# A change to a kernel

A Trainium2 kernel in raw Bass. Each change is traced through the code before it is run; then its result is given, and at the end why.

## The inputs

The reference program's inputs, by name, type and shape:

~~~text
L0_attn_x: float32 [8, 512, 256]
L0_attn_Wq: float32 [256, 256]
L0_attn_bq: float32 [256]
L0_attn_Wk: float32 [256, 256]
L0_attn_bk: float32 [256]
L0_attn_Wv: float32 [256, 256]
L0_attn_bv: float32 [256]
L0_attn_Wo: float32 [256, 256]
L0_attn_bo: float32 [256]
L0_ffn_expert_embeddings: float32 [8, 256]
L0_ffn_first_linear: float32 [8, 512, 256]
L0_ffn_second_linear: float32 [8, 256, 512]
L0_c: float32 [8, 256]
L0_wmod: float32 [256, 1536]
~~~

## The kernel

This version passes the check below. Parts that the changes do not touch are left out, as marked.

~~~python
from collections import namedtuple
from contextlib import ExitStack
import concourse.bass as bass
from concourse import mybir
F32 = mybir.dt.float32
F32R = mybir.dt.float32r
BF16 = mybir.dt.bfloat16
I32 = mybir.dt.int32
U32 = mybir.dt.uint32
ALU = mybir.AluOpType
ACT = mybir.ActivationFunctionType
AX = mybir.AxisListType
P = 128
BATCH, SEQ, D = 8, 512, 256
HEADS, HD = 16, 16
KH = D // P
# ... lines 17 to 19 left out
GROUPS = P // ROWS32
# ... lines 21 to 30 left out
MODS = 6
SA, CA, GA, SB, CB, GB = range(MODS)
Batch = namedtuple("Batch", "n h p")
def batch(h, p):
    return Batch(2 * h + p, h, p)
def full(ap):
    return ap.bitcast(F32)
def wait(eng, sem, value):
    if isinstance(value, int) and value <= 0:
        return
    eng.wait_ge(sem, value)
def steps(eng, step):
    last = BATCH // 2
# ... lines 44 to 53 left out
def adaln_kernel(nc, x, wqT, wkT, wvT, woT, biases, bo, embT, w1T, w2T, cT, wmod, out):
# ... lines 55 to 63 left out
    with ctx:
        def sb(name, shape, dt=F32):
# ... lines 66 to 73 stand in the diff
        neg_b = sb("neg_b", [P, 2, KH])
        bo_row = sb("bo_row", [1, D])
        ident = sb("ident", [P, P])
        same_head = sb("same_head", [P, P])
        head_sum = sb("head_sum", [P, KH, HEADS])
# ... lines 79 to 82 left out
        ones = sb("ones", [P, SEQ])
# ... lines 84 to 92 left out
        c_sb = sb("c_sb", [P, KH, BATCH])
        c_exp = sb("c_exp", [P, KH, BATCH])
        silu = sb("silu", [P, KH, BATCH])
        mod_T = sb("mod_T", [P, 4, KH, BATCH])
        bo_all = sb("bo_all", [P, D])
# ... lines 98 to 150 left out
        def first(name, shape, dt=F32):
            return first_ctx.enter_context(nc.sbuf_tensor(name, shape, dt))
        q_bd = [first(f"q_bd{p}", [P, KH, 2, SEQ]) for p in range(2)]
        kT = [first(f"kT{p}", [P, KH, SEQ]) for p in range(2)]
        h1T = first("h1T", [P, KH, SEQ])
        q_exp = first("q_exp", [P, KH, SEQ])
        k_exp = first("k_exp", [P, KH, SEQ])
        kcum = first("kcum", [P, KH, SEQ])
        rden = [first(f"rden{p}", [P, KH, SEQ]) for p in range(2)]
        sT = [first(f"sT{r}", [P, HEADS, P]) for r in range(2)]
        v_pad = [first(f"v_pad{p}", [P, TILES, HEADS // 2, 4, HD]) for p in range(2)]
# ... lines 162 to 168 stand in the diff
        def pair(name, shape, dt=F32):
            return [sb(f"{name}{q}", shape, dt) for q in range(2)]
# ... lines 171 to 173 left out
        xg = pair("xg", [P, SLOT_TILES, ROW])
        aside = pair("aside", [P, SLOT_TILES, EXPERTS + D])
# ... lines 176 to 182 stand in the diff
        mod_abs = flat[1][:, 0:2 * D].rearrange("b (m d) -> b m d", m=2)
        mod_sign = flat[1][:, 2 * D:4 * D].rearrange("b (m d) -> b m d", m=2)
        bv_wide = sT[1][:, HEADS - KH:HEADS, :]
        two = [ctx.enter_context(nc.psum_tensor(f"bank{i}", [P, 512], F32)) for i in range(2)]
        quad = ctx.enter_context(nc.psum_tensor("quad", [P, GROUPS, 512], F32))
        last2 = [ctx.enter_context(nc.psum_tensor(f"bank{i}", [P, 512], F32)) for i in (6, 7)]
        bank = two + [quad[:, r, :] for r in range(GROUPS)] + last2
        ring = bank[0:2]
# ... lines 191 to 204 stand in the diff
            gap_on e2_on small oh_on carry_on sum_on slot_on slots_on lists_on row_on
            tok_on list_ld back_ld gT_mm x_hi_on x_lo_on m1_mm in_hi_on in_lo_on aside_on w_hi_on w_lo_on w_ld m2_mm y_on scat
        """.split()
        S = {n: sem(n) for n in names}
# ... lines 209 to 231 left out
        def loads_of(e, q):
            return 16 * (e // 2 + 1) if isinstance(e, int) else (e + 2 - q) * 8
        def tok(t):
            return slice(t * P, (t + 1) * P)
        def wide(ap, shape):
# ... lines 237 to 254 stand in the diff
            def load_ga(b):
                wait(sp, S["wog_on"], KH * (b.n - 1))
                sp.dma_start(ga_all[b.p][:, :], mod_dram[b.n, GA * D:(GA + 1) * D].partition_broadcast(P))\
                    .then_inc(ga_in[b.p], 16)
            def load_mod(b):
                wait(sp, rows_out, 32 * (b.n - 1))
                sp.dma_start(mod_all[b.p][:, :, :].rearrange("p m d -> p (m d)"),
                             mod_dram[b.n, SB * D:MODS * D].partition_broadcast(P))\
                    .then_inc(mod_in[b.p], 16)
            def spread_den(b):
                sp.wait_ge(S["den_on"], b.n + 1)
                sp.dma_start(den_dram[b.n], den_sb[:, :]).then_inc(den_out, 16)
                sp.wait_ge(den_out, 16 * (b.n + 1))
                wait(sp, S["rden_on"], b.n)
                sp.dma_start(den_flat[:, :], den_dram[b.n].rearrange("h (g t) -> (h g) t", g=P // HEADS))\
                    .then_inc(den_in, 16)
            def spread_rden(b):
                sp.wait_ge(S["rden_on"], b.n + 1)
                sp.dma_start(rden_dram[b.n].rearrange("h (g t) -> (h g) t", g=P // HEADS), rden_flat[:, :])\
                    .then_inc(rden_out, 16)
                sp.wait_ge(rden_out, 16 * (b.n + 1))
# ... lines 276 to 279 left out
            def load_expert(e, q):
                wait(sp, S["w_lo_on"], 2 * (e - 1) - 1)
                wait(sp, S["gT_mm"], KH * (e - 1))
                sp.dma_start(w1_sb[q][:, :, :], w1T[e].rearrange("(k p) i -> p k i", p=P))\
                    .then_inc(w1_in[q], 16)
                wait(sp, S["w_lo_on"], 2 * (e - 1))
                sp.dma_start(w2_sb[q][:, :, :], w2T[e].rearrange("(k p) d -> p k d", p=P))\
                    .then_inc(w2_in[q], 16)
# ... lines 288 to 297 stand in the diff
                if front:
                    if isinstance(front.n, int) and front.n == 0:
                        wait(sp, S["gate_on"], 4)
                        sp.dma_start(mod_dram, mod_sb[:, :, :].rearrange("b m d -> b (m d)"))\
                            .then_inc(S["mod_out"], 16)
                        wait(sp, S["mod_out"], 16)
# ... lines 304 to 306 left out
                if not attend and route:
                    wait(sp, S["sc_on"], TILES * 2 * BATCH)
# ... lines 309 to 312 left out
                if route:
                    sp.wait_ge(S["row_on"], 2 * (route.n + 1))
                    sp.dma_start(row_tiles[route.n, :, :, 0:ROW_G], h2[:, :, :]).then_inc(rows_out, 16)
# ... lines 316 to 322 left out
            wait(sp, S["scat"], 16 * LISTS)
            for p in range(2):
                wait(sp, x1_out[p], 16 * BATCH // 2)
        @block.gpsimd
        def _(gp):
            gp.memset(ident[:, :], 0.0).then_inc(S["ident_on"], 1)
            gp.memset(causal[:, :, :], 1.0).then_inc(S["mask_on"], 1)
            gp.memset(same_head[:, :], 1.0).then_inc(S["mask_on"], 1)
            gp.memset(ones[:, :], 1.0).then_inc(S["const_on"], 1)
            gp.memset(neg_half[:, :], -0.5).then_inc(S["const_on"], 1)
# ... lines 333 to 357 left out
            def norm1(b):
                hold(gp, S["mean1"], TILES * (b.n + 1))
                hold(gp, S["xn_on"], TILES * b.n)
                base = 4 * b.n
                gp.tensor_scalar(var1[:, :], mv1[:, :, 1], EPS, None, ALU.add).then_inc(S["rstd1_on"], 1)
                gp.tensor_scalar(negm1[:, :], mv1[:, :, 0], -1.0, None, ALU.mult).then_inc(S["rstd1_on"], 1)
                gp.wait_ge(S["rstd1_on"], base + 2)
                gp.tensor_tensor(rstd1[:, :], var1[:, :], neg_half[:, :], ALU.pow).then_inc(S["rstd1_on"], 1)
                gp.wait_ge(S["rstd1_on"], base + 3)
                gp.tensor_tensor(shift1[:, :], negm1[:, :], rstd1[:, :], ALU.mult).then_inc(S["rstd1_on"], 1)
# ... lines 368 to 389 left out
            def norm2(b):
                hold(gp, S["mean2"], TILES * (b.n + 1))
                hold(gp, S["xhat_on"], TILES * b.n)
                gp.tensor_scalar(var2[:, :], mv2[:, :, 1], EPS, None, ALU.add).then_inc(S["rstd2_on"], 1)
                gp.tensor_scalar(negm2[:, :], mv2[:, :, 0], -1.0, None, ALU.mult).then_inc(S["rstd2_on"], 1)
# ... lines 395 to 397 left out
                gp.tensor_tensor(shift2[:, :], negm2[:, :], rstd2[:, :], ALU.mult).then_inc(S["rstd2_on"], 1)
            def row_h(b):
# ... lines 400 to 407 left out
                gp.tensor_tensor(h2[:, :, 0:D], h2[:, :, 0:D],
                                 mod_all[b.p][:, 0, :].unsqueeze(1).to_broadcast(shape), ALU.add)\
                    .then_inc(S["row_on"], 1)
            def step(early, front, attend, route):
                if attend:
                    x_and_bias(attend)
                if route:
# ... lines 415 to 425 stand in the diff
                wait(gp, S["gT_mm"], KH * (e - 1))
                wait(gp, S["aside_on"], e - 1)
                gp.tensor_copy(list_in[q][:, :], tok_i[:, 0, bass.ds(SLOT_TILES * e, SLOT_TILES)])\
# ... lines 429 to 449 left out
            wait(gp, rows_out, 32 * BATCH)
            for p in range(2):
                wait(gp, x1_out[p], 16 * BATCH // 2)
# ... lines 453 to 461 left out
                scatter(e, e % 2)
        @block.scalar
# ... lines 464 to 473 stand in the diff
                for t in range(TILES):
                    act.activation(xn[:, t, :], x_sb[b.p][:, t, :], ACT.Identity,
                                   bias=shift1[:, t:t + 1], scale=rstd1[:, t:t + 1]).then_inc(S["xn_on"], 1)
# ... lines 477 to 486 stand in the diff
            def exp_min(w, out, k, source, done, count):
                act.activation(out[:, k, :], source[:, :], ACT.Relu, bias=neg_b[:, w, k:k + 1],
                               scale=-1.0).then_inc(S[done], 1)
                act.wait_ge(S[done], count + 1)
                act.activation(out[:, k, :], out[:, k, :], ACT.Exp, scale=-1.0).then_inc(S[done], 1)
# ... lines 492 to 502 stand in the diff
                for s in range(2):
                    act.activation(q_bd[b.p][:, :, s, :], qT[b.p][:, :, :], ACT.Copy,
                                   scale=of_head[:, s:s + 1]).then_inc(S["q_bd_on"], 1)
            def front_v(b):
                for r in range(2):
                    act.wait_ge(S["v_mm"], 2 * b.n + r + 1)
                    for t in range(2):
                        act.activation(v_pad[b.p][:, 2 * r + t, :, 0:4:3, :],
                                       V_BANK[r][:, t * D:(t + 1) * D]
                                       .rearrange("p (a b c) -> p a b c", b=2, c=HD), ACT.Copy)\
                            .then_inc(S["v_on"], 1)
            def front_kt(b, r):
                act.wait_ge(S["kt_mm"], 2 * b.n + r + 1)
                n = 2 if r == 0 else TILES - 3
                act.activation(k_tok[b.p][:, 2 * r:2 * r + n, :],
                               KT_BANK[r][:, 0:n * D].rearrange("p (t d) -> p t d", d=D), ACT.Copy)\
                    .then_inc(S["k_tok_on"], 1)
# ... lines 520 to 526 stand in the diff
                wait(act, S["h2_on"], b.n)
                for t in range(TILES):
                    act.activation(xhat[:, t, :], x1[b.p][:, t, :], ACT.Identity,
                                   bias=shift2[:, t:t + 1], scale=rstd2[:, t:t + 1]).then_inc(S["xhat_on"], 1)
            def route_h(b):
                if isinstance(b.n, int) and b.n == 0:
                    wait(act, S["modT_on"], 2)
                for j, k in enumerate(RH_ORDER):
                    act.wait_ge(S["rh_mm"], KH * b.n + j + 1)
                    act.activation(h2T[:, k, :], RH_BANK[k][:, :], ACT.Identity,
                                   bias=mod_T[:, 2, k, bass.ds(b.n, 1)],
                                   scale=mod_T[:, 3, k, bass.ds(b.n, 1)]).then_inc(S["h2T_on"], 1)
            def route_e(b):
                act.wait_ge(S["gap_on"], b.n + 1)
                act.activation(e2[:, :], gap[:, :], ACT.Exp).then_inc(S["e2_on"], 1)
# ... lines 542 to 548 stand in the diff
                        wait(act, S["of_on"], 2)
                    front_h(front)
# ... lines 551 to 553 left out
                if route:
                    normalise_x1(route)
# ... lines 556 to 570 stand in the diff
                for k in range(KH):
                    act.wait_ge(S["gT_mm"], KH * e + k + 1)
                    act.activation(x_hi[q][:, k, :], bank[k][:, :], ACT.Copy)\
                        .then_inc(S["x_hi_on"], 1)
                wait(act, S["y_on"], SLOT_TILES * (e - 1))
                act.activation(aside[q][:, :, :], xg[q][:, :, ROW_W:ROW], ACT.Copy).then_inc(S["aside_on"], 1)
            def weights_hi(e, q):
                wait(act, S["m2_mm"], SLOT_TILES * (e - 1))
                wait(act, w1_in[q], loads_of(e, q))
                act.activation(w1_hi[q][:, :, :], w1_sb[q][:, :, :], ACT.Copy).then_inc(S["w_hi_on"], 1)
                wait(act, w2_in[q], loads_of(e, q))
                act.activation(w2_hi[q][:, :, :], w2_sb[q][:, :, :], ACT.Copy).then_inc(S["w_hi_on"], 1)
# ... lines 583 to 601 left out
        def _(pe):
            mm = nc.tensor.matmul
            pe.wait_ge(S["silu_on"], 3)
# ... lines 605 to 637 stand in the diff
                    wait(pe, S["k_tok_on"], 2 * b.n)
                elif not isinstance(b.n, int) or b.n >= 3:
                    wait(pe, S["lists_on"], b.n - 2)
                for t in range(TILES):
# ... lines 642 to 689 stand in the diff
                for t in range(2 if r == 0 else TILES - 3):
                    for k in range(KH):
                        last = nc.tensor.transpose(KT_BANK[r][:, t * D + k * P:t * D + (k + 1) * P],
                                                   kT[b.p][:, k, tok(2 * r + t)], ident[:, :])
                last.then_inc(S["kt_mm"], 1)
            def front_den(b):
# ... lines 696 to 708 stand in the diff
                            wait(pe, S["masked"], 2 * (TILES * b.n + t) - 1 + r // 2)
                        at = slice(ROWS32 * r, ROWS32 * (r + 1))
                        last = mm(quad[:, r, k * 2 * P:(k + 1) * 2 * P].rearrange("p (s i) -> p s i", s=2),
                                  kT[b.p][at, k, tok(t)], q_bd[b.p][at, k, :, tok(t)], start=True, stop=True)
                        if k == KH - 1 and r % 2 == 1:
                            last.then_inc(S["sc_on"], 1)
            def numerator(b, t):
                pe.wait_ge(S["masked"], 2 * (TILES * b.n + t + 1))
                wait(pe, S["x1_on"], TILES * b.n + t)
                if t == 0:
                    pe.wait_ge(S["v_on"], 4 * (b.n + 1))
                else:
                    wait(pe, S["state_on"], (TILES - 1) * b.n + t)
                    for k in range(KH):
                        mm(o_bank[:, k * P:(k + 1) * P], state[(t - 1) % 2][:, k, :],
                           qT[b.p][:, k, tok(t)], start=True, stop=False, skip_group_check=True)
# ... lines 725 to 728 left out
            def heads_of(b, t, k):
                for h in range(HPH):
# ... lines 731 to 733 left out
                    last = mm(o_bank[at:at + 32, k * P:(k + 1) * P], pair[:, 32 * (h % 2):32 * (h % 2) + 32],
                              sT[t % 2][:, 4 * (h // 2) + 2 * k + h % 2, :], start=(t == 0 and h % 2 == 0), stop=(h % 2 == 1),
                              skip_group_check=True)
                if k == KH - 1:
                    last.then_inc(S["oT_mm"], 1)
            def update_state(b, t):
                if t == 0:
                    pe.wait_ge(S["k_tok_on"], 2 * (b.n + 1))
                    pe.wait_ge(S["v_on"], 4 * (b.n + 1))
                wait(pe, S["state_on"], (TILES - 1) * b.n + t)
                for k in range(KH):
                    last = mm(kv_bank[:, k * P:(k + 1) * P].rearrange("p (a b c) -> p a b c", b=2, c=HD),
# ... lines 746 to 756 left out
            def route_h(b, k, front):
                if k == 1:
                    pe.wait_ge(S["xhat_on"], TILES * (b.n + 1))
                    if front:
                        pe.wait_ge(S["k_on"], KH * front.n + 1)
                    else:
                        wait(pe, S["lists_on"], b.n)
                elif front:
                    pe.wait_ge(S["q_on"], KH * (front.n + 1))
                else:
                    wait(pe, S["k_tok_on"], 2 * BATCH)
# ... lines 768 to 779 left out
            def route_counts(b, front):
                pe.wait_ge(S["oh_on"], b.n + 1)
                wait(pe, S["carry_on"], b.n)
                if front:
                    pe.wait_ge(S["k_tok_on"], 2 * front.n + 1)
# ... lines 785 to 794 left out
            def route_lists(b):
                pe.wait_ge(S["slots_on"], b.n + 1)
                for c in range(2 * TILES):
                    last = mm(LIST_BANK[:, 0:3 * LISTS], in_slot[:, c, :],
                              in_list[:, c, :, :].rearrange("p a l -> p (a l)"), start=(c == 0),
# ... lines 800 to 816 stand in the diff
                    scores(attend, 1)
                if front:
                    front_q(front, 0)
                if attend:
                    update_state(attend, 1)
                    numerator(attend, 0)
                    scores(attend, 2)
# ... lines 824 to 905 left out
        def _(dve):
            v = nc.vector
            v.memset(v_pad[0][:, :, :, :, :], 0.0).then_inc(S["zero_v"], 1)
            dve.wait_ge(S["c_neg"], 1)
            v.tensor_scalar(c_exp[:, :, :], c_exp[:, :, :], 1.0, None, ALU.add).then_inc(S["silu_on"], 1)
            dve.wait_ge(S["silu_on"], 1)
            v.reciprocal(c_exp[:, :, :], c_exp[:, :, :]).then_inc(S["silu_on"], 1)
            dve.wait_ge(S["silu_on"], 2)
            v.tensor_tensor(silu[:, :, :], c_sb[:, :, :], c_exp[:, :, :], ALU.mult).then_inc(S["silu_on"], 1)
            v.memset(v_pad[1][:, :, :, :, :], 0.0).then_inc(S["zero_v"], 1)
# ... lines 916 to 918 left out
            v.memset(head_sum[:, :, :], 0.0).then_inc(S["head_on"], 1)
            dve.wait_ge(S["mask_on"], 5)
            dve.wait_ge(S["const_on"], 8)
            v.tensor_copy(causal_bf[:, :], causal[:, 0, :])
            v.tensor_reduce(odd_head[:, :], same_head[:, :].rearrange("p (g s d) -> p g s d", s=2, d=HD)[:, :, 1, 0],
                            AX.X, ALU.add).then_inc(S["of_on"], 1)
            dve.wait_ge(S["of_on"], 1)
            v.tensor_copy(of_head[:, 1:2], odd_head[:, :])
            v.tensor_scalar(of_head[:, 0:1], odd_head[:, :], -1.0, 1.0, ALU.mult, ALU.add)\
                .then_inc(S["of_on"], 1)
            dve.wait_ge(S["head_on"], 1)
# ... lines 930 to 964 stand in the diff
                v.tensor_scalar(mod_sign[:, :, :], gates, 0.0, 2.0, ALU.is_ge, ALU.mult)\
                    .then_inc(S["gate_on"], 1)
                dve.wait_ge(S["gate_on"], 3)
                v.tensor_scalar(mod_abs[:, :, :], mod_abs[:, :, :], 0.25, None, ALU.max)\
                    .then_inc(S["bias_on"], 1)
# ... lines 970 to 987 stand in the diff
                    v.bn_stats(stat1[:, t, :], x_sb[b.p][:, t, :]).then_inc(S["stats1"], 1)
                hold(dve, S["stats1"], TILES * (b.n + 1))
                for t in range(TILES):
                    v.bn_aggr(mv1[:, t, :], stat1[:, t, :]).then_inc(S["mean1"], 1)
# ... lines 992 to 1002 stand in the diff
                dve.wait_ge(S["k_on"], KH * b.n + k + 1)
                wait(dve, S["den_mm"], b.n)
                v.tensor_tensor_scan(kcum[:, k, :], ones[:, :], kT[b.p][:, k, :], 0.0,
                                     ALU.mult, ALU.add).then_inc(S["kcum_on"], 1)
# ... lines 1007 to 1010 left out
            def normalise(b, t):
# ... lines 1012 to 1015 left out
                v.tensor_tensor(oT[t % 2][:, :, :], o_bank[:, 0:KH * P].rearrange("p (k i) -> p k i", k=KH),
                                rden[b.p][:, :, tok(t)], ALU.mult).then_inc(S["oT_on"], 1)
            def mask(b, t):
                if t == 0 and isinstance(b.n, int) and b.n == 0:
                    wait(dve, S["mod_out"], 16)
                wait(dve, S["oT_mm"], TILES * b.n + t - 1)
                for a in range(2):
                    dve.wait_ge(S["sc_on"], 2 * (TILES * b.n + t) + a + 1)
                    v.tensor_tensor(sT[t % 2][:, 8 * a:8 * (a + 1), :].rearrange("p (r s) i -> p r (s i)", s=2),
                                    quad[:, 2 * a:2 * a + 2, :].rearrange("p r (k c) -> p (r k) c", k=KH),
                                    causal[:, :, :].rearrange("p s i -> p (s i)").unsqueeze(1)
                                    .to_broadcast([P, 4, 2 * P]), ALU.mult).then_inc(S["masked"], 1)
# ... lines 1028 to 1046 left out
            def chain(b):
                done = [0]
# ... lines 1049 to 1092 left out
            def keep_carry(b):
# ... lines 1094 to 1098 left out
                v.tensor_tensor(carry[:, :], carry[:, :], tiles_sum[:, :], ALU.add).then_inc(S["carry_on"], 1)
            def route_slots(b, mark):
# ... lines 1101 to 1104 left out
                v.scalar_tensor_tensor(out=slot[:, :, :], in0=count, scalar=float(CAP), in1=slot[:, :, :],
                                       op0=ALU.is_le, op1=ALU.mult).then_inc(S["slot_on"], 1)
# ... lines 1107 to 1112 left out
            def route_places(b, mark):
# ... lines 1114 to 1128 left out
                for c in range(2 * TILES):
                    ins = v.tensor_scalar(in_slot[:, c, :], iota_128[:, :],
                                          part_f[:, 0, c // 2, c % 2:c % 2 + 1], None, ALU.is_equal)
                ins.then_inc(S["slots_on"], 1)
            def route_lists(b):
# ... lines 1134 to 1151 stand in the diff
                    q_max(front, 1)
                if attend:
                    mask(attend, 1)
                if front:
                    k_max(front, 0)
                    q_max(front, 0)
# ... lines 1158 to 1178 left out
                if route:
                    done, mark = chain(route)
# ... lines 1181 to 1283 left out
~~~

## The check

Each version is built for the chip and then run in the instruction-level simulator with its race detector on. The run must end, and the outputs must be finite and agree with the reference within bounds. A version can fail by a data race, a semaphore race, a deadlock, NaN or inf, wrong values, a read of memory that it has not written, or a refusal by the build. The simulator fills memory that was never written with NaN and refuses most reads of bytes that still belong to an earlier tile.

## Change 1, to the kernel above

~~~diff
--- before.py
+++ after.py
@@ -66,8 +66,7 @@
             return ctx.enter_context(nc.sbuf_tensor(name, shape, dt))
         def sem(name):
             return ctx.enter_context(nc.semaphore(name))
-        wo_sb = sb("wo_sb", [P, KH, D])
-        wqkv_hi, wqkv_lo = (sb(f"wqkv_{part}", [P, 3, KH, D], F32R) for part in ("hi", "lo"))
+        wq_sb, wk_sb, wv_sb, wo_sb = (sb(f"w{c}_sb", [P, KH, D]) for c in "qkvo")
         emb_sb = sb("emb_sb", [P, KH, EXPERTS])
         bias_in = sb("bias_in", [P, 3, KH])
         bias_p1 = sb("bias_p1", [P, 2, KH])
@@ -162,7 +161,6 @@
         qT = [first(f"qT{p}", [P, KH, SEQ]) for p in range(2)]
         k_tok = [first(f"k_tok{p}", [P, TILES - 1, D]) for p in range(2)]
         den_sb = first("den_sb", [HEADS, SEQ])
-        h1_hi, h1_lo = (first(f"h1_{part}", [P, KH, SEQ], F32R) for part in ("hi", "lo"))
         xhat = first("xhat", [P, TILES, D])
         qk = kcum
         first_ctx.close()
@@ -176,7 +174,6 @@
         x_hi, x_lo = pair("x_hi", [P, KH, CAP], F32R), pair("x_lo", [P, KH, CAP], F32R)
         in_hi, in_lo = pair("in_hi", [P, IB, CAP], F32R), pair("in_lo", [P, IB, CAP], F32R)
         y_sb = x1
-        wqkv_sb = [rden[j // 2][:, j % 2, :].rearrange("p (k d) -> p k d", k=KH) for j in range(3)]
         wmod_sb = [qT[0], qT[1], kT[0]]
         flat = [sT[r][0:BATCH, :, :].rearrange("b h i -> b (h i)") for r in range(2)]
         mod_sb = flat[0][:, 0:MODS * D].rearrange("b (m d) -> b m d", m=MODS)
@@ -191,14 +188,22 @@
         kv_bank = last2[0]
         o_bank = last2[1]
         Q_ORDER, RH_ORDER = (1, 0), (1, 0)
-        Q_BANK, K_BANK, RH_BANK = (ring[0], ring[0]), (ring[1], ring[1]), (ring[0], ring[1])
-        V_BANK, KT_BANK = (ring[1], ring[0]), (ring[1], ring[0])
-        DEN_BANK, LOGIT_BANK, COUNT_BANK, LIST_BANK = ring[0], ring[0], ring[1], ring[1]
+        RH_BANK, V_BANK, KT_BANK = (ring[0], ring[1]), (ring[1], ring[0]), (ring[1], ring[0])
+        LOGIT_BANK, COUNT_BANK, LIST_BANK = ring[0], ring[1], ring[1]
+        MOD_BANK = (bank[4], bank[6], bank[7])
+        def is_first(b):
+            return isinstance(b.n, int) and b.n == 0
+        def q_bank(b, k):
+            return bank[2 + k] if is_first(b) else ring[0]
+        def k_bank(b, k):
+            return bank[4 + k] if is_first(b) else ring[1]
+        def den_bank(b):
+            return bank[2] if is_first(b) else ring[0]
         names = """
-            w_in c_in mod_out ident_on mask_on const_on of_on zero_v c_neg silu_on mod_mm
+            w_in wo_in c_in mod_out ident_on mask_on const_on of_on zero_v c_neg silu_on mod_mm
             mod_ev gate_on mod_t modT_on bias_on bvw_on bo_mm bo_on
             stats1 mean1 rstd1_on xn_on h_mm q_mm k_mm v_mm kt_mm den_mm
-            h1T_on h1_hi_on h1_lo_on qkv_hi_on qkv_lo_on q_expd q_on k_expd k_on v_on k_tok_on
+            h1T_on q_expd q_on k_expd k_on v_on k_tok_on
             kcum_on qk_on den_on rden_on head_on
             q_bd_on sc_on masked oT_mm oT_on kv_mm state_on wo_mm wog_on bog_on xb_on x1_on
             stats2 mean2 rstd2_on xhat_on h2_on rh_mm lg_mm count_mm list_mm h2T_on logits_on top_on topi_on
@@ -237,18 +242,20 @@
             return ap.to_broadcast(shape)
         @block.sync
         def _(sp):
-            sp.dma_start(c_sb[:, :, :], cT.rearrange("(k p) b -> p k b", p=P)).then_inc(S["c_in"], 16)
-            for j in range(3):
+            def load_wmod(j):
                 sp.dma_start(wmod_sb[j][:, :, :],
                              wmod[:, j * 2 * D:(j + 1) * 2 * D].rearrange("(k p) m -> p k m", p=P))\
                     .then_inc(wmod_in[j], 16)
+            sp.dma_start(c_sb[:, :, :], cT.rearrange("(k p) b -> p k b", p=P)).then_inc(S["c_in"], 16)
+            load_wmod(0)
             def load_weights():
-                loads = [(wqkv_sb[0], wqT), (wqkv_sb[1], wkT), (wqkv_sb[2], wvT), (wo_sb[:, :, :], woT),
-                         (emb_sb[:, :, :], embT)]
-                for to, of in loads:
-                    sp.dma_start(to, of.rearrange("(k p) m -> p k m", p=P)).then_inc(S["w_in"], 16)
                 sp.dma_start(bias_in[:, :, :], biases).then_inc(S["w_in"], 16)
-                sp.dma_start(bo_row[:, :], bo.rearrange("(a d) -> a d", a=1)).then_inc(S["w_in"], 16)
+                for to, of in ((wq_sb, wqT), (wk_sb, wkT), (wv_sb, wvT)):
+                    sp.dma_start(to[:, :, :], of.rearrange("(k p) m -> p k m", p=P)).then_inc(S["w_in"], 16)
+            def load_later_weights():
+                for to, of in ((wo_sb, woT), (emb_sb, embT)):
+                    sp.dma_start(to[:, :, :], of.rearrange("(k p) m -> p k m", p=P)).then_inc(S["wo_in"], 16)
+                sp.dma_start(bo_row[:, :], bo.rearrange("(a d) -> a d", a=1)).then_inc(S["wo_in"], 16)
             def load_x(b):
                 wait(sp, S["xb_on"], b.n - 1)
                 sp.dma_start(x_sb[b.p][:, :, :], x_tiles[b.n]).then_inc(x_in[b.p], 16)
@@ -288,10 +295,15 @@
             def step(early, front, attend, route):
                 if attend:
                     spread_rden(attend)
-                if early:
+                if early and isinstance(early.n, int) and early.n == 0:
                     load_x(early)
-                    if isinstance(early.n, int) and early.n == 0:
-                        load_weights()
+                    load_weights()
+                    load_x(batch(0, 1))
+                    load_wmod(1)
+                    load_wmod(2)
+                    load_later_weights()
+                elif early and not (isinstance(early.n, int) and early.n == 1):
+                    load_x(early)
                 if route:
                     sp.wait_ge(S["x1_on"], TILES * (route.n + 1))
                     sp.dma_start(out_tiles[route.n], x1[route.p][:, :, :]).then_inc(x1_out[route.p], 16)
@@ -415,11 +427,13 @@
                     norm2(route)
                 if attend:
                     gate_weights(attend)
+                if early and not attend:
+                    norm1(early)
                 if front:
                     q_times_kcum(front)
                 if route:
                     row_h(route)
-                if early:
+                if early and attend:
                     norm1(early)
             steps(gp, step)
             def gather(e, q):
@@ -464,10 +478,6 @@
         def _(act):
             act.wait_ge(S["c_in"], 16)
             act.activation(c_exp[:, :, :], c_sb[:, :, :], ACT.Exp, scale=-1.0).then_inc(S["c_neg"], 1)
-            def split_weights():
-                wait(act, S["w_in"], 16 * 7)
-                for j in range(3):
-                    act.activation(wqkv_hi[:, j, :, :], wqkv_sb[j], ACT.Copy).then_inc(S["qkv_hi_on"], 1)
             def normalise_x(b):
                 act.wait_ge(S["rstd1_on"], 4 * (b.n + 1))
                 wait(act, S["h_mm"], KH * b.n)
@@ -477,10 +487,6 @@
             def front_h(b):
                 for k in range(KH):
                     act.wait_ge(S["h_mm"], KH * b.n + k + 1)
-                    act.activation(h1_hi[:, k, :], ring[k][:, :], ACT.Identity,
-                                   bias=mod_T[:, 0, k, bass.ds(b.n, 1)],
-                                   scale=mod_T[:, 1, k, bass.ds(b.n, 1)]).then_inc(S["h1_hi_on"], 1)
-                for k in range(KH):
                     act.activation(h1T[:, k, :], ring[k][:, :], ACT.Identity,
                                    bias=mod_T[:, 0, k, bass.ds(b.n, 1)],
                                    scale=mod_T[:, 1, k, bass.ds(b.n, 1)]).then_inc(S["h1T_on"], 1)
@@ -492,11 +498,11 @@
             def exp_q(b, k):
                 done = KH * b.n + Q_ORDER.index(k)
                 act.wait_ge(S["q_mm"], done + 1)
-                exp_min(0, q_exp, k, Q_BANK[k], "q_expd", 2 * done)
+                exp_min(0, q_exp, k, q_bank(b, k), "q_expd", 2 * done)
             def exp_k(b, k):
                 done = KH * b.n + k
                 act.wait_ge(S["k_mm"], done + 1)
-                exp_min(1, k_exp, k, K_BANK[k], "k_expd", 2 * done)
+                exp_min(1, k_exp, k, k_bank(b, k), "k_expd", 2 * done)
             def spread_q(b):
                 act.wait_ge(S["q_on"], KH * (b.n + 1))
                 wait(act, S["sc_on"], TILES * 2 * (b.n - 1))
@@ -520,7 +526,7 @@
             def front_den(b):
                 act.wait_ge(S["den_mm"], b.n + 1)
                 wait(act, den_out, 16 * b.n)
-                act.activation(den_sb[:, :], DEN_BANK[0:HEADS, :], ACT.Copy).then_inc(S["den_on"], 1)
+                act.activation(den_sb[:, :], den_bank(b)[0:HEADS, :], ACT.Copy).then_inc(S["den_on"], 1)
             def normalise_x1(b):
                 act.wait_ge(S["rstd2_on"], 4 * (b.n + 1))
                 wait(act, S["rh_mm"], KH * b.n)
@@ -542,7 +548,6 @@
             def step(early, front, attend, route):
                 if front:
                     if isinstance(front.n, int) and front.n == 0:
-                        split_weights()
                         wait(act, S["modT_on"], 1)
                         wait(act, S["bias_on"], 2)
                         wait(act, S["zero_v"], 2)
@@ -556,15 +561,21 @@
                     route_h(route)
                 if front:
                     exp_k(front, 1)
+                    if is_first(front):
+                        normalise_x(early)
                     front_v(front)
                 if route:
                     route_e(route)
                 if front:
                     front_kt(front, 0)
-                    front_den(front)
-                    front_kt(front, 1)
+                    if is_first(front):
+                        front_kt(front, 1)
+                        front_den(front)
+                    else:
+                        front_den(front)
+                        front_kt(front, 1)
                     spread_q(front)
-                if early:
+                if early and not (front and is_first(front)):
                     normalise_x(early)
             steps(act, step)
             def turn_rows(e, q):
@@ -605,33 +616,47 @@
             def modulate(j):
                 pe.wait_ge(wmod_in[j], 16)
                 for k in range(KH):
-                    last = mm(bank[4 + j][0:BATCH, :], silu[:, k, :], wmod_sb[j][:, k, :],
+                    last = mm(MOD_BANK[j][0:BATCH, :], silu[:, k, :], wmod_sb[j][:, k, :],
                               start=(k == 0), stop=(k == KH - 1))
                 last.then_inc(S["mod_mm"], 1)
+            def turn_modulation(to, first):
+                for j in range(2):
+                    for k in range(KH):
+                        last = nc.tensor.transpose(to[:, (j * KH + k) * BATCH:(j * KH + k + 1) * BATCH],
+                                                   mod_sb[:, first + j, k * P:(k + 1) * P],
+                                                   ident[0:BATCH, 0:BATCH])
+                last.then_inc(S["mod_t"], 1)
+            def project_biases():
+                pe.wait_ge(S["bvw_on"], KH)
+                pe.wait_ge(S["wo_in"], 16 * 3)
+                for k in range(KH):
+                    mm(bank[7][:, 0:D], bv_wide[:, k, :], wo_sb[:, k, :], start=(k == 0), stop=False)
+                mm(bank[7][:, 0:D], ones[0:1, 0:P], bo_row[:, :], start=False, stop=True).then_inc(S["bo_mm"], 1)
             modulate(0)
-            modulate(1)
             pe.wait_ge(S["ident_on"], 2)
             pe.wait_ge(S["mod_ev"], 2)
-            for j in range(2):
-                for k in range(KH):
-                    last = nc.tensor.transpose(bank[3][:, (j * KH + k) * BATCH:(j * KH + k + 1) * BATCH],
-                                               mod_sb[:, j, k * P:(k + 1) * P], ident[0:BATCH, 0:BATCH])
-            last.then_inc(S["mod_t"], 1)
-            modulate(2)
-            pe.wait_ge(S["gate_on"], 1)
-            for j in range(2):
-                for k in range(KH):
-                    last = nc.tensor.transpose(bank[7][:, (j * KH + k) * BATCH:(j * KH + k + 1) * BATCH],
-                                               mod_sb[:, SB + j, k * P:(k + 1) * P], ident[0:BATCH, 0:BATCH])
-            last.then_inc(S["mod_t"], 1)
-            pe.wait_ge(S["bvw_on"], KH)
-            pe.wait_ge(S["w_in"], 16 * 7)
+            turn_modulation(bank[3], SA)
+            pe.wait_ge(S["w_in"], 16 * 4)
             pe.wait_ge(S["const_on"], 2)
-            for k in range(KH):
-                mm(bank[2][:, 0:D], bv_wide[:, k, :], wo_sb[:, k, :], start=(k == 0), stop=False)
-            mm(bank[2][:, 0:D], ones[0:1, 0:P], bo_row[:, :], start=False, stop=True).then_inc(S["bo_mm"], 1)
             pe.wait_ge(S["mask_on"], 5)
             pe.wait_ge(S["head_on"], 3)
+            def first_step(b):
+                front_h(b, 0)
+                front_h(b, 1)
+                pe.wait_ge(S["h1T_on"], KH)
+                for m in (1, 0):
+                    project(q_bank(b, m), wq_sb, m).then_inc(S["q_mm"], 1)
+                    project(k_bank(b, 1 - m), wk_sb, 1 - m).then_inc(S["k_mm"], 1)
+                modulate(1)
+                front_v(b, 0, None)
+                modulate(2)
+                front_v(b, 1, None)
+                front_kt(b, 0)
+                front_kt(b, 1)
+                pe.wait_ge(S["gate_on"], 1)
+                turn_modulation(bank[6], SB)
+                front_den(b)
+                project_biases()
             def front_h(b, k):
                 if k == 0:
                     pe.wait_ge(S["xn_on"], TILES * (b.n + 1))
@@ -642,48 +667,42 @@
                     last = nc.tensor.transpose(ring[k][:, tok(t)], xn[:, t, k * P:(k + 1) * P],
                                                ident[:, :])
                 last.then_inc(S["h_mm"], 1)
-            def project(to, b, j, m):
-                def part(w, h, first=False, last=False):
-                    for k in range(KH):
-                        ins = mm(to[:, :], w[:, j, k, m * P:(m + 1) * P], h[:, k, :],
-                                 start=(first and k == 0), stop=(last and k == KH - 1))
-                    return ins
-                part(wqkv_hi, h1_hi, first=True)
-                part(wqkv_lo, h1_hi)
-                pe.wait_ge(S["h1_lo_on"], KH * (b.n + 1))
-                return part(wqkv_hi, h1_lo, last=True)
+            def project(to, w, m):
+                for k in range(KH):
+                    last = mm(to[:, :], w[:, k, m * P:(m + 1) * P], h1T[:, k, :],
+                              start=(k == 0), stop=(k == KH - 1))
+                return last
             def front_q(b, m):
                 if m == 1:
-                    if isinstance(b.n, int) and b.n == 0:
-                        wait(pe, S["qkv_lo_on"], 3)
-                    pe.wait_ge(S["h1_hi_on"], KH * (b.n + 1))
-                    pe.wait_ge(S["h1T_on"], KH * b.n + 1)
+                    pe.wait_ge(S["h1T_on"], KH * (b.n + 1))
                 else:
                     pe.wait_ge(S["q_on"], KH * b.n + 1)
-                project(Q_BANK[m], b, 0, m).then_inc(S["q_mm"], 1)
+                project(q_bank(b, m), wq_sb, m).then_inc(S["q_mm"], 1)
             def front_k(b, m, route):
                 if m == 1:
                     pe.wait_ge(S["k_on"], KH * b.n + 1)
                     if route:
                         pe.wait_ge(S["h2T_on"], KH * route.n + 1)
-                if m == 0:
-                    pe.wait_ge(S["h1T_on"], KH * (b.n + 1))
-                project(K_BANK[m], b, 1, m).then_inc(S["k_mm"], 1)
+                project(k_bank(b, m), wk_sb, m).then_inc(S["k_mm"], 1)
             def front_v(b, r, route):
-                if r == 0:
+                if is_first(b):
+                    pass
+                elif r == 0:
                     pe.wait_ge(S["k_on"], KH * (b.n + 1))
                 elif route:
                     pe.wait_ge(S["logits_on"], route.n + 1)
                 else:
                     pe.wait_ge(S["q_on"], KH * (b.n + 1))
                 for t in range(2):
-                    for i, (h, w) in enumerate(((h1_hi, wqkv_hi), (h1_lo, wqkv_hi), (h1_hi, wqkv_lo))):
-                        for k in range(KH):
-                            last = mm(V_BANK[r][:, t * D:(t + 1) * D], h[:, k, tok(2 * r + t)],
-                                      w[:, 2, k, :], start=(i == 0 and k == 0), stop=(i == 2 and k == KH - 1))
+                    for k in range(KH):
+                        last = mm(V_BANK[r][:, t * D:(t + 1) * D], h1T[:, k, tok(2 * r + t)],
+                                  wv_sb[:, k, :], start=(k == 0), stop=(k == KH - 1))
                 last.then_inc(S["v_mm"], 1)
             def front_kt(b, r):
-                if r == 0:
+                if is_first(b):
+                    wait(pe, S["k_on"], KH)
+                    pe.wait_ge(S["v_on"], 2 * r + 2)
+                elif r == 0:
                     pe.wait_ge(S["v_on"], 4 * b.n + 2)
                 else:
                     pe.wait_ge(S["den_on"], b.n + 1)
@@ -696,13 +715,15 @@
                 pe.wait_ge(S["v_on"], 4 * (b.n + 1))
                 pe.wait_ge(S["qk_on"], KH * (b.n + 1))
                 for k in range(KH):
-                    last = mm(DEN_BANK[0:HEADS, :], head_sum[:, k, :], qk[:, k, :], start=(k == 0),
+                    last = mm(den_bank(b)[0:HEADS, :], head_sum[:, k, :], qk[:, k, :], start=(k == 0),
                               stop=(k == KH - 1))
                 last.then_inc(S["den_mm"], 1)
             def scores(b, t):
                 if t == 0:
                     pe.wait_ge(S["q_bd_on"], 2 * (b.n + 1))
                     pe.wait_ge(S["k_on"], KH * (b.n + 1))
+                    if is_first(b):
+                        wait(pe, S["den_on"], 1)
                 for k in range(KH):
                     for r in range(GROUPS):
                         if k == 0 and r % 2 == 0:
@@ -800,17 +821,21 @@
                               stop=(c == 2 * TILES - 1))
                 last.then_inc(S["list_mm"], 1)
             def step(early, front, attend, route):
+                if front and is_first(front):
+                    first_step(front)
+                    return
                 if front:
                     front_h(front, 0)
+                if attend:
+                    scores(attend, 0)
+                if front:
                     front_h(front, 1)
-                if attend:
-                    scores(attend, 0)
                 if route:
                     out_project(route, 3)
+                if front:
+                    front_q(front, 1)
                 if attend:
                     update_state(attend, 0)
-                if front:
-                    front_q(front, 1)
                 if front:
                     front_k(front, 0, route)
                 if attend:
@@ -930,35 +955,36 @@
             for k in range(KH):
                 v.tensor_copy(head_sum[:, k, k * HPH:(k + 1) * HPH], same_head[:, 0:P:HD])\
                     .then_inc(S["head_on"], 1)
-            def setup():
-                for j in range(3):
-                    dve.wait_ge(S["mod_mm"], j + 1)
-                    v.tensor_copy(mod_sb[:, 2 * j:2 * j + 2, :],
-                                  bank[4 + j][0:BATCH, :].rearrange("b (m d) -> b m d", m=2))\
-                        .then_inc(S["mod_ev"], 1)
-                    if j == 0:
-                        dve.wait_ge(S["mod_ev"], 1)
-                        v.tensor_scalar(mod_sb[:, CA, :], mod_sb[:, CA, :], 1.0, None, ALU.add)\
-                            .then_inc(S["mod_ev"], 1)
-                        dve.wait_ge(S["w_in"], 16 * 7)
-                        v.tensor_scalar(bias_p1[:, :, :], bias_in[:, 0:2, :], 1.0, None, ALU.add)\
-                            .then_inc(S["bias_on"], 1)
-                        v.tensor_scalar(neg_b[:, :, :], bias_in[:, 0:2, :], -1.0, None, ALU.mult)\
-                            .then_inc(S["bias_on"], 1)
-                        for k in range(KH):
-                            v.tensor_scalar(bv_wide[:, k, :], ones[:, 0:P], bias_in[:, 2, k:k + 1], None,
-                                            ALU.mult).then_inc(S["bvw_on"], 1)
-                        dve.wait_ge(S["mod_t"], 1)
-                        v.tensor_copy(mod_T[:, 0:2, :, :],
-                                      bank[3][:, 0:2 * KH * BATCH]
-                                      .rearrange("p (j k b) -> p j k b", j=2, k=KH)).then_inc(S["modT_on"], 1)
+            def keep_modulation(j):
+                dve.wait_ge(S["mod_mm"], j + 1)
+                v.tensor_copy(mod_sb[:, 2 * j:2 * j + 2, :],
+                              MOD_BANK[j][0:BATCH, :].rearrange("b (m d) -> b m d", m=2))\
+                    .then_inc(S["mod_ev"], 1)
+            def keep_turned(source, n):
+                dve.wait_ge(S["mod_t"], n + 1)
+                v.tensor_copy(mod_T[:, 2 * n:2 * n + 2, :, :],
+                              source[:, 0:2 * KH * BATCH].rearrange("p (j k b) -> p j k b", j=2, k=KH))\
+                    .then_inc(S["modT_on"], 1)
+            def setup_front():
+                keep_modulation(0)
+                dve.wait_ge(S["mod_ev"], 1)
+                v.tensor_scalar(mod_sb[:, CA, :], mod_sb[:, CA, :], 1.0, None, ALU.add)\
+                    .then_inc(S["mod_ev"], 1)
+                keep_turned(bank[3], 0)
+                dve.wait_ge(S["w_in"], 16 * 4)
+                v.tensor_scalar(bias_p1[:, :, :], bias_in[:, 0:2, :], 1.0, None, ALU.add)\
+                    .then_inc(S["bias_on"], 1)
+                v.tensor_scalar(neg_b[:, :, :], bias_in[:, 0:2, :], -1.0, None, ALU.mult)\
+                    .then_inc(S["bias_on"], 1)
+                for k in range(KH):
+                    v.tensor_scalar(bv_wide[:, k, :], ones[:, 0:P], bias_in[:, 2, k:k + 1], None,
+                                    ALU.mult).then_inc(S["bvw_on"], 1)
+            def setup_gates():
+                keep_modulation(1)
+                keep_modulation(2)
                 dve.wait_ge(S["mod_ev"], 4)
                 v.tensor_scalar(mod_sb[:, CB, :], mod_sb[:, CB, :], 1.0, None, ALU.add)\
                     .then_inc(S["gate_on"], 1)
-                dve.wait_ge(S["mod_t"], 2)
-                v.tensor_copy(mod_T[:, 2:4, :, :],
-                              bank[7][:, 0:2 * KH * BATCH]
-                              .rearrange("p (j k b) -> p j k b", j=2, k=KH)).then_inc(S["modT_on"], 1)
                 gates = mod_sb[:, GA:MODS:GB - GA, :]
                 v.scalar_tensor_tensor(out=mod_abs[:, :, :], in0=gates, scalar=-1.0, in1=gates,
                                        op0=ALU.mult, op1=ALU.max).then_inc(S["gate_on"], 1)
@@ -970,18 +996,10 @@
                 dve.wait_ge(S["bias_on"], 3)
                 v.scalar_tensor_tensor(out=gates, in0=mod_sign[:, :, :], scalar=-1.0, in1=mod_abs[:, :, :],
                                        op0=ALU.add, op1=ALU.mult).then_inc(S["gate_on"], 1)
+            def setup_biases():
+                keep_turned(bank[6], 1)
                 dve.wait_ge(S["bo_mm"], 1)
-                v.tensor_copy(bo_all[:, :], bank[2][:, 0:D]).then_inc(S["bo_on"], 1)
-            def split_weights():
-                for j in range(3):
-                    dve.wait_ge(S["qkv_hi_on"], j + 1)
-                    v.tensor_tensor(wqkv_lo[:, j, :, :], wqkv_sb[j], full(wqkv_hi[:, j, :, :]), ALU.subtract)\
-                        .then_inc(S["qkv_lo_on"], 1)
-            def h_low(b):
-                for k in range(KH):
-                    dve.wait_ge(S["h1T_on"], KH * b.n + k + 1)
-                    v.tensor_tensor(h1_lo[:, k, :], h1T[:, k, :], full(h1_hi[:, k, :]), ALU.subtract)\
-                        .then_inc(S["h1_lo_on"], 1)
+                v.tensor_copy(bo_all[:, :], bank[7][:, 0:D]).then_inc(S["bo_on"], 1)
             def early_stats(b):
                 dve.wait_ge(x_in[b.p], 16 * (b.h + 1))
                 for t in range(TILES):
@@ -992,11 +1010,11 @@
             def q_max(b, k):
                 done = KH * b.n + Q_ORDER.index(k)
                 dve.wait_ge(S["q_expd"], 2 * done + 2)
-                v.scalar_tensor_tensor(out=qT[b.p][:, k, :], in0=Q_BANK[k][:, :], scalar=bias_p1[:, 0, k:k + 1],
+                v.scalar_tensor_tensor(out=qT[b.p][:, k, :], in0=q_bank(b, k)[:, :], scalar=bias_p1[:, 0, k:k + 1],
                                        in1=q_exp[:, k, :], op0=ALU.add, op1=ALU.max).then_inc(S["q_on"], 1)
             def k_max(b, k):
                 dve.wait_ge(S["k_expd"], 2 * KH * b.n + 2 * k + 2)
-                v.scalar_tensor_tensor(out=kT[b.p][:, k, :], in0=K_BANK[k][:, :],
+                v.scalar_tensor_tensor(out=kT[b.p][:, k, :], in0=k_bank(b, k)[:, :],
                                        scalar=bias_p1[:, 1, k:k + 1], in1=k_exp[:, k, :],
                                        op0=ALU.add, op1=ALU.max).then_inc(S["k_on"], 1)
             def k_sum(b, k):
@@ -1134,18 +1152,28 @@
                 dve.wait_ge(S["list_mm"], b.n + 1)
                 v.tensor_tensor(lists[:, :, :], LIST_BANK[:, 0:3 * LISTS].rearrange("p (a l) -> p a l", a=3),
                                 lists[:, :, :], ALU.add).then_inc(S["lists_on"], 1)
+            def first_step(early, b):
+                setup_front()
+                dve.wait_ge(S["rstd1_on"], 4)
+                early_stats(early)
+                q_max(b, 1)
+                k_max(b, 0)
+                k_sum(b, 0)
+                q_max(b, 0)
+                k_max(b, 1)
+                k_sum(b, 1)
+                setup_gates()
+                setup_biases()
             def step(early, front, attend, route):
+                if front and is_first(front):
+                    first_step(early, front)
+                    return
                 if attend:
                     invert_den(attend)
                     mask(attend, 0)
                 if route:
                     residual(route, 3)
                     mean2(route)
-                if front:
-                    if isinstance(front.n, int) and front.n == 0:
-                        setup()
-                        split_weights()
-                    h_low(front)
                 if attend:
                     keep_state(attend, 0)
                 if front:
~~~

### Trace

1. Hunks in order, what each touches.
- Weights: `wqkv_hi`/`wqkv_lo` become plain fp32 `wq_sb`, `wk_sb`, `wv_sb`; `h1_hi`/`h1_lo` and the `wqkv_sb` views of `rden` go.
- Banks: batch 0 gets q in 2 and 3, k in 4 and 5, den in 2; `MOD_BANK` is (4, 6, 7). The hi/lo semaphores go and `wo_in` comes.
- SP: `load_wmod(0)` first, then x 0, four `w_in` loads, x 1, `load_wmod(1)`, `load_wmod(2)`, three `wo_in` loads.
- GpSimd: `norm1(early)` moves ahead of `q_times_kcum` when there is no `attend`.
- ACT: the weight split and the `h1_hi` copy go; batch 0 gets `normalise_x(early)` before `front_v`, and `front_den` after `front_kt(front, 1)`.
- PE: `turn_modulation`, `project_biases`, `first_step`; a one-product `project`; changed waits in `front_q/k/v/kt`; `scores` waits for `den_on`; the step order shifts.
- DVE: `setup` splits into `setup_front`, `setup_gates`, `setup_biases`; the new `first_step` puts q/k work between them.

2. Space and operands. `wqkv_hi` and `wqkv_lo` took 3·2·256·4 = 6144 B each per partition. The three new weights take 2048 B each, 6144 B together, and the two h1 parts also leave, so space shrinks. `project` takes `w[:, k, m*P:(m+1)*P]` and `h1T[:, k, :]`, both fp32 in SBUF, with a 512-column fp32 output of one bank. These are legal.

3. Does `w_in` reach its new counts? `load_weights` issues bias, q, k and v, which is 4·16 = 64. PE and DVE wait for `16 * 4`. `load_later_weights` issues wo, emb and bo, which is 48, and `project_biases` waits for `16 * 3`. Each wait is for the full total, so mixed completions do not matter.

4. Can the first step stall? PE `modulate(0)` needs `wmod_in[0]` and silu. DVE `setup_front` gives `mod_ev` 1 and 2, then PE turns into bank 3 and `mod_t` becomes 1. DVE then raises `modT_on` to 1 and `bias_on` to 2. ACT `front_h` waits for those and raises `h1T_on` to 2, and PE projects q1, k0, q0, k1. DVE's `q_max`/`k_max` sequence has the same order. ACT's `exp_k(front, 1)` precedes `normalise_x(early)`, which needs `rstd1_on` 8 from GpSimd. GpSimd's `norm1` of batch 1 needs `mean1` from `early_stats(early)` and `xn_on` of TILES. `early_stats` runs before `q_max`, and SP has queued x 1. After k1, DVE enters `setup_gates`, which needs `mod_mm` 2 and 3; PE reaches both modulations without needing gates. No cycle shows in the printed lines.

5. Banks in that step. Bank 4 held modulation 0; PE waited for `mod_ev` 2 before k0 goes there. Bank 3 is read by `keep_turned(bank[3], 0)`; q1 follows `h1T_on`, which ACT raises only after `modT_on`. Bank 6 takes the second turn after `gate_on` 1, which follows `mod_ev` 4 and so the copy out of bank 6. Bank 7 is copied out by the same point, before `project_biases`. Den reuses bank 2 after `qk_on`; q0 there was consumed by `q_max(b, 0)`, which DVE issues ahead of `k_max(b, 1)`, and PE's `front_kt` has waited for `k_on` 2 by then. V and KT in the ring follow `h1T_on` and `v_on` 2 and 4. These accesses are ordered by printed waits.

6. What memory do the delayed modulation weights use? The unchanged line is `wmod_sb = [qT[0], qT[1], kT[0]]`. For j = 0, qT[0] is consumed by `modulate(0)` before `mod_mm` 1, and DVE's `q_max` of batch 0 comes after `keep_modulation(0)`. That one closes. For j = 1, qT[1] belongs to batch 1; `q_max` of batch 1 stands after `setup_gates` on DVE, which waits for `mod_mm` 2. That closes as well.

7. For j = 2 the buffer is kT[0]. Is it free of batch 0? `batch(0, 0)` has p = 0, and `k_max` writes `out=kT[b.p][:, k, :]`, so batch 0 writes kT[0], planes 0 and 1, both inside `first_step` before `setup_gates`. Its only printed wait is `dve.wait_ge(S["k_expd"], 2 * KH * b.n + 2 * k + 2)`, that is 2 and then 4.

8. Following `k_expd` back: ACT `exp_k` waits `k_mm`; PE `project` waits `h1T_on`; ACT `front_h` waits `h_mm`, `modT_on` 1 and `bias_on` 2; those rest on `wmod_in[0]`, x 0 and `w_in` 64. `wmod_in[2]` appears only in `modulate(2)`, which PE runs after all four projections, after `modulate(1)` and after `front_v(b, 0, None)`. So the DMA writing kT[0] is not ordered with `k_max` writing the same bytes. SP's earlier queueing gives no help, because SP waits on nothing of it, and the Trainium skill's DMA page states that completion order across DMAs is given only by the completion semaphore, not by issue order.

9. The second pair on kT[0]: PE `modulate(2)` reads `wmod_sb[2][:, k, :]` while `k_max(b, 0)` and `k_max(b, 1)` write there. `front_v` for batch 0 passes its wait with `pass`, so PE need not await `k_on` before `modulate(2)`, and DVE does not await `mod_mm` 3 before `k_max`. Neither order is enforced. If k lands first, `modulate(2)` multiplies by keys instead of weights; if the load lands last, `front_kt` and the scores use weights instead of keys. In the old order `setup` waited for `mod_mm` 3 before any `k_max`, which closed both; the removed block took that wait with it.

10. Other places. ACT's `spread_q` and `scores` for batch 0 follow `q_on`/`den_on`. `gate_weights` on GpSimd reads in left-out lines, so its dependence on `wo_in` cannot be seen here. `mod_sb` in sT[0] is released to `mask` through `mod_out` 16, unchanged.

11. Weighing. Nothing printed stalls the first step, and sizes shrink. The unordered load and read of kT[0] against batch 0's `k_max` exists on every schedule, is met in the first step, and comes ahead of any value comparison. The forecast is a data race on kT[0]; wrong values are what would remain were the detector silent.

Verdict before the run: it fails with a data race (chance of passing: 3 in 100).

### Result

The version failed with a data race.

~~~text
RaceCondition: Single-core race (core 0)
WRITE(kT0) without proper synchronization with prior op READ(kT0) which is PE instruction #29, but this WRITE is only synchronized with PE instructions through #18.
Prior Instruction I-1774 :  PE Matmult wait:S[wmod_in2]>=16 out=[dt.float32@bank7_set:[[512, 8], [1, 512]]] in=[dt.float32@kT0_set:[[1024, 128], [1, 512]], dt.float32@silu_set:[[16, 128], [1, 8]]] start_tensor_calc=True stop_tensor_calc=False tile_size=(128, 32) tile_position=(0, 0) 
Current Instruction I-3788 : DVE TensorScalarPtr wait:S[k_expd]>=2 out=[dt.float32@kT0_set:[[1024, 128], [1, 512]]] in=[dt.float32@quad_set+1024:[[2048, 128], [1, 512]], dt.float32@bias_p1_set+2:[[4, 128], [1, 1]], dt.float32@k_exp_set:[[1024, 128], [1, 512]]] op0=AluOpType.add reverse0=False op1=AluOpType.max reverse1=False apply_transpose=False is_tensor_scalar_addr=False is_scalar_tensor_tensor=True is_tensor_tensor_scan=False negate_second_output=False  update:S[k_on]++1
~~~

## Trying a fix

Steps 7 to 9 found this fault. `wmod_sb[2]` is `kT[0]`: PE instruction #29, a matmul of `modulate(2)`, reads `kT0_set`, and DVE's `k_max` for batch 0, waiting only for `k_expd` 2, overwrites it, ordered after PE #18 only. The repair needs a buffer that batch 0 leaves alone: `kT[1]`. A similar slip stands at bank 6, where `update_state` can overwrite what `keep_turned(bank[6], 1)` reads.

~~~diff
--- before.py
+++ after.py
@@ -175,5 +175,5 @@
         in_hi, in_lo = pair("in_hi", [P, IB, CAP], F32R), pair("in_lo", [P, IB, CAP], F32R)
         y_sb = x1
-        wmod_sb = [qT[0], qT[1], kT[0]]
+        wmod_sb = [qT[0], qT[1], kT[1]]
         flat = [sT[r][0:BATCH, :, :].rearrange("b h i -> b (h i)") for r in range(2)]
         mod_sb = flat[0][:, 0:MODS * D].rearrange("b (m d) -> b m d", m=MODS)
@@ -628,4 +628,5 @@
                 last.then_inc(S["mod_t"], 1)
             def project_biases():
+                pe.wait_ge(S["modT_on"], 2)
                 pe.wait_ge(S["bvw_on"], KH)
                 pe.wait_ge(S["wo_in"], 16 * 3)
~~~

`kT[1]` has the same shape and is first written by batch 1's `k_max`, behind `setup_gates` and its wait for `mod_mm` 3. The load and the read then both precede that write. The wait for `modT_on` 2 needs only `mod_t` 2, which PE has already issued, so it closes no cycle, and it orders bank 6 for `update_state`. The remaining risk is a second fault in the reordered steps, perhaps around `wo_in` in left-out lines. Passing is likely. Chance of passing: 80 in 100.

The patched version failed with a data race.

~~~text
RaceCondition: Single-core race (core 0)
READ(qT0) without proper synchronization with prior op WRITE(qT0) which is DVE instruction #42, but this READ is only synchronized with DVE instructions through #41.
Prior Instruction I-3793 : DVE TensorScalarPtr wait:S[q_expd]>=4 out=[dt.float32@qT0_set:[[1024, 128], [1, 512]]] in=[dt.float32@quad_set:[[2048, 128], [1, 512]], dt.float32@bias_p1_set:[[4, 128], [1, 1]], dt.float32@q_exp_set:[[1024, 128], [1, 512]]] op0=AluOpType.add reverse0=False op1=AluOpType.max reverse1=False apply_transpose=False is_tensor_scalar_addr=False is_scalar_tensor_tensor=True is_tensor_tensor_scan=False negate_second_output=False  update:S[q_on]++1
[cut]
~~~

### A second try, on top of the first

The race on `kT[0]` is gone, and one that it hid now shows. DVE #42 is the batch-0 `q_max` that waits for `q_expd` 4. `Q_ORDER` makes that plane 0, in `qT[0]`. In `first_step` it stands directly after `k_sum(b, 0)`, so #41, through which the READ is ordered, is that scan with `kcum_on` 1. The message is cut before the reader; likely it is `q_times_kcum`, which multiplies q by `kcum` plane by plane and leans on `kcum_on` alone. The ordinary step issues `k_max(front, 0)` and then `q_max(front, 0)`, with `k_sum` likely behind both, so there the count covers q too. The change's new order sets this off. The repair makes `kcum_on` 1 follow `q_max(b, 0)`; doing so in `first_step` needs no edit to the left-out reader.

~~~diff
--- before.py
+++ after.py
@@ -1160,6 +1160,6 @@
                 q_max(b, 1)
                 k_max(b, 0)
+                q_max(b, 0)
                 k_sum(b, 0)
-                q_max(b, 0)
                 k_max(b, 1)
                 k_sum(b, 1)
~~~

With the swap, `kcum_on` 1 follows both `q_max` calls, so a reader waiting for it is ordered after every batch-0 write of `qT[0]`. `q_max(b, 0)` needs `q_expd` 4, for which PE's q0 projection and ACT's `exp_q` wait on no `kcum_on`, so no cycle arises, and all counts stay. The open risk is a third fault in left-out readers, such as one of `wo_sb` that leaned on the old `w_in` total. Chance of passing: 80 in 100.

The patched version passed the check.

The pass confirms that the swap ends the `qT[0]` race and, with kT[1], that both reported races are gone; the patched version was not run on a chip. The reader behind `kcum_on` stays a guess at left-out lines. Neither message names bank 6, so the slip there rests on reading the code. No run tested the `modT_on` wait alone: it holds back `project_biases` too, where `update_state` could carry it. `k_sum(b, 0)` gives up its place ahead of `q_max(b, 0)`.

## Why change 1 failed

A write must be ordered after an earlier read of the same bytes: so says the first message. In the passing kernel DVE's `setup()` waited for `mod_mm` 3 before any `k_max`; in the change that wait is in `setup_gates()`, behind both `k_max` calls of batch 0.

The second message gives the reverse rule: a read must follow the write whose value it takes, and an increment issued before that write does not cover it.

A chip could be harmed by the first fault too: the Trainium skill says the engines synchronise only through semaphores, and none orders the kT[0] pair, so `modulate(2)` could multiply by keys (not run).

The trace in hindsight. The forecast of a data race on kT[0] was right. Steps 7 and 9 decided it. The result confirms step 9's pair, PE read against DVE write; step 8's pair, the load against `k_max`, follows from the same missing order but is not named in the message.

A second race, on `qT[0]`, was hidden behind it, and the trace names it nowhere. Step 4 compares the order of `q_max` and `k_max` but does not ask where `k_sum(b, 0)` stands among them.

Step 1 is false in "`load_wmod(0)` first": the `c_sb` load is issued before it. Recounted and right: 6144 B, `w_in` 64, `wo_in` 48, `k_expd` 2 and 4, `mod_ev` 4 before `gate_on` 1.

Step 10's `gate_weights` rests on left-out lines. Step 4's finding of no cycle was open while the run stopped at the race; the patched version ran to its end.

To carry over. When setup work is moved later past a first batch's compute, check each scratch buffer that setup borrows from a batch tensor: find the first write to that tensor and what orders it after the last scratch read, be it a wait of its own or an earlier one on the same engine. When a first step gets its own order, check also which earlier writes each increment used to cover.
